# A change to a kernel

A Trainium2 kernel in raw Bass. Each change is traced through the code before it is run; then its result is given, and at the end why.

## The inputs

From the reference program:

~~~python
kernel_name = 'mk_adaln_attn_ffn_d1_seqx_r8_e214e0'
~~~

The reference program's inputs, by name, type and shape:

~~~text
x: float32 [8, 128, 512]
itok_B_0_7: int32 [8]
itok_B_0_23: int32 [8]
L0_cond_W: float32 [512, 512]
L0_cond_Wr: float32 [8, 512]
L0_cond_A: float32 [8, 16, 512]
L0_cond_B: float32 [8, 512, 16]
L0_attn_up_w: float32 [128, 512]
L0_attn_gate_w: float32 [128, 512]
L0_attn_local_point: float32 [128]
L0_attn_local_approx_output: float32 [512, 128]
L0_attn_fuse_weight: float32 [512, 128, 6]
L0_attn_discount_factor: float32 [6]
L0_attn_ffn_gate_w: float32 [1248, 512]
L0_attn_ffn_up_w: float32 [1248, 512]
L0_attn_ffn_down_w: float32 [512, 1248]
L0_cond2_W: float32 [512, 512]
L0_cond2_b: float32 [512]
L0_cond2_lora_As: float32 [32, 512, 16]
L0_cond2_lora_Bs: float32 [32, 16, 512]
L0_ffn_w1: float32 [1376, 512]
L0_ffn_w3: float32 [1376, 512]
L0_ffn_w2: float32 [512, 1376]
L0_ffn_lora_A1: float32 [16, 512]
L0_ffn_lora_B1: float32 [1376, 16]
L0_ffn_lora_A3: float32 [16, 512]
L0_ffn_lora_B3: float32 [1376, 16]
L0_ffn_lora_A2: float32 [16, 1376]
L0_ffn_lora_B2: float32 [512, 16]
~~~

## The kernel

This version passes the check below. Parts that the changes do not touch are left out, as marked.

~~~python
from contextlib import ExitStack
import concourse.bass as bass
from concourse import mybir
ALU = mybir.AluOpType
ACT = mybir.ActivationFunctionType
AX = mybir.AxisListType
F32 = mybir.dt.float32
F32R = mybir.dt.float32r
I32 = mybir.dt.int32
BF16 = mybir.dt.bfloat16
P = 128
BATCH, SEQ, D = 8, 128, 512
TOKENS = BATCH * SEQ
HALVES = 2
# ... lines 15 to 21 left out
F1, F2 = 1248, 1376
# ... lines 23 to 56 left out
BLOCKS = [(s,) + b for s in range(2)
          for b in [("u", 0), ("u", 1), ("u", 2), ("u", 3), ("u", 4), ("d", 0), ("d", 1),
                    ("u", 5), ("u", 6), ("u", 7), ("u", 8), ("d", 2), ("d", 3), ("u", 9)] + [("u", 10)] * s]
F2 = 14
LAST, END = F2 - 1, len(BLOCKS) - 1
# ... lines 62 to 92 left out
B11, B21, B22, T1, T2, T3, T4 = range(7)
B12 = T4
G_SUM, G_SPLIT = {}, {}
_sums = _splits = 0
for _s in range(2):
    for _c in range(0, TAIL, 2):
        for _k, _names in ((0, ("T1",)), (1, ("T2", "T3")), (1, ("T4",))):
# ... lines 100 to 102 left out
        for _k, _names in ((0, ("T1",)), (1, ("T2", "T3")), (1, ("B21", "B22")), (1, ("T4",))):
# ... lines 104 to 111 left out
for _what in [("block", _q) for _q in range(F2, END + 1)] + [("piece", _j) for _j in range(3)]:
# ... lines 113 to 118 left out
def build(nc, x, ids_b, slot_ids, small, pieces, parts, lora_a, lora_b, stk_up, out):
    with ExitStack() as ctx:
# ... lines 121 to 132 left out
        HF = nc.alloc_sbuf_tensor_at("HF", [P, HALVES, KC, N], F32, offset=HT_AT + T2 * 2 * SLOT_BYTES)
# ... lines 134 to 138 left out
        T = sb("T", [P, 8, N])
# ... lines 140 to 168 left out
        XS = [[HT[:, T2 + k // 2, k % 2] for k in range(KC)], [G[:, KC + k] for k in range(KC)]]
# ... lines 170 to 174 left out
        H = [[HT[:, (B11, B21)[c // 2], c % 2] for c in range(KC)], [HT[:, (B12, B22)[c // 2], c % 2] for c in range(KC)]]
        XS2 = [[HT[:, T1 + k // 2, k % 2] for k in range(KC)], [HT[:, T4, 0], HT[:, T4, 1], G[:, 10], G[:, 11]]]
# ... lines 177 to 182 left out
        HFQ = [{B11: HF[:, 0, 0:2], B21: HF[:, 0, 2:4], B12: HF[:, 1, 0:2], B22: HF[:, 1, 2:4]},
               {B11: HF2[0][:], B21: HF2[1][:], B12: HF2[2][:], B22: HF2[3][:]}]
# ... lines 185 to 221 left out
        hi_base = sem("hi_base")
# ... lines 223 to 252 left out
        t_made = sem("t_made")
# ... lines 254 to 286 left out
        def base2(h, c):
            return KC * (HALVES + h) + c + 1
        def t_count(k):
            return 6 + 3 * k
# ... lines 291 to 322 left out
        def a_wait(q):
            return {0: (res_added, 3), 1: (res_added, 5), F2: (hi_base, base2(0, 3)),
                    F2 + 1: (hi_base, base2(0, 0))}.get(q) or a_free(q - 2)
        def b_wait(q):
            return {0: (res_added, 4), 1: (res_added, 6), F2: (hi_base, base2(1, 0)),
                    F2 + 1: (hi_base, base2(1, 1))}.get(q) or b_free(q - 2)
        def c_wait(q):
            return {0: (res_added, 2), F2: (hi_base, base2(1, 2))}.get(q) or c_free(q - 1)
        def e_wait(q):
            return {0: (res_added, 1), F2: (hi_base, base2(1, 3))}.get(q) or (copied_e, q)
# ... lines 333 to 376 left out
        def _(pool):
# ... lines 378 to 391 left out
            pool.wait_ge(g_ready, G_SPLIT[0, TAIL - 1, "T4"])
# ... lines 393 to 406 left out
            for q in range(F2 + 2, END + 1):
# ... lines 408 to 411 left out
        def _(act):
# ... lines 413 to 484 left out
            def t_hi(op, src, made, count):
                act.wait_ge(t_made, made)
                copy(HT[:, op, :, 0, :], src).then_inc(hi_t, 1)
# ... lines 488 to 506 left out
            def delta_hi(q):
                n = merged_by_dma(q)
                if n == 1:
                    act.wait_ge(lora_ready, HALVES)
                else:
                    act.wait_ge(merged_in, 16 * (n - 1))
                act.wait_ge(merge_done, MERGE["block", q] + 1)
                nc.scalar.activation(delta[:], PS[:, 6:8, :].rearrange("p b n -> p (b n)"), ACT.Copy,
                                     scale=SCALING).then_inc(delta_out, 1)
# ... lines 516 to 527 left out
            def copy_ab(q):
                act.wait_ge(*b_wait(q))
                act.wait_ge(p1_done, q + 1)
                copy(bank_b(q), bank_a(q)).then_inc(copied_ab, 1)
            def copy_bc(q):
                act.wait_ge(*c_wait(q))
                act.wait_ge(p6_done, q + 1)
                copy(bank_c(q), bank_b(q)).then_inc(copied_bc, 1)
# ... lines 536 to 551 left out
            def t1_hi(s, c):
                act.wait_ge(g_summed, G_SUM[s, c, "T1"])
                copy(g_ops(s, c, B11, T1, 0), T[:, 2:7:4, :]).then_inc(hi_g, 1)
            def t23_hi(s, c):
                act.wait_ge(g_summed, G_SUM[s, c, "T2"])
                copy(g_ops(s, c, T2, 1, 0), T[:, 6:8, :]).then_inc(hi_g, 1)
            def b2_hi(s, c):
                for h in range(HALVES):
                    act.wait_ge(g_mul[h], unit(s, c) + 1)
                copy(g_ops(s, c, B21, 1, 0), T[:, 2:4, :]).then_inc(hi_g, 1)
            def t4_hi(s, c):
                act.wait_ge(g_summed, G_SUM[s, c, "T4"])
                copy(g_op(s, c, T4)[:, 0, :], T[:, 2, :]).then_inc(hi_g, 1)
            def steady(q):
# ... lines 566 to 568 left out
                if q < END:
                    part1_hi(q + 1, p4_done, q)
                copy_bc(q)
                if F2 < q <= END - 2:
                    delta_hi(q + 2)
                if q == END:
# ... lines 575 to 583 left out
                if q < END:
                    part2_hi(q + 1)
                if q == END:
# ... lines 587 to 599 left out
                if q < END:
                    copy_ab(q + 1)
# ... lines 602 to 606 left out
                if q == END:
# ... lines 608 to 610 left out
            def last(q):
                s2_hi(1)
                copy_bc(q)
# ... lines 614 to 617 left out
                block_silu(q, 0)
                tail_hi(1)
                for k in range(2):
                    w_hi(P_W2 + k, W2[k])
                block_silu(q, 1)
                for k in range(2, KC):
                    w_hi(P_W2 + k, W2[k])
                for h in range(HALVES):
                    tail_g_hi(0, C1 - 1, h)
            def tail2_hi(j):
                act.wait_ge(p4_done, END - 1)
                act.wait_ge(merged, MERGED["piece", j])
                copy(tail_w2(j)[:, 0, :], raw_slot(P_TAIL2 + j)).then_inc(hi_w, 1)
            def su_hi(q):
                act.wait_ge(su_in, 16 * (q + 1))
                if q:
                    act.wait_ge(merge_done, MERGE["block", POS[1, 2 * q - 1]] + 1)
                copy(SU[:], su_raw[:]).then_inc(hi_su, 1)
            act.wait_ge(upgate_done, 4)
            t_hi(T1, HFQ[0][B11], 1, 1)
            t_hi(T4, HFQ[0][B21], 4, 2)
            act.wait_ge(t_ready, 2)
            t_hi(T2, HFQ[0][B22], 4, 3)
            act.wait_ge(t_ready, 3)
            t_hi(T3, T[:, 6:8, :], 4, 4)
            part1_hi(0, order_done, 4)
            part2_hi(0)
            copy_ab(0)
            part1_hi(1, approx_done, 2 * KC)
            copy_e(0)
            copy_bc(0)
            part2_hi(1)
            block_silu(0, 0)
            copy_ab(1)
            block_silu(0, 1)
            for q in range(1, LAST):
                steady(q)
            last(LAST)
            def x1_hi(h):
                for c in range(KC):
                    act.wait_ge(x1_done, KC * h + c + 1)
                    copy(XS2[h][c][:, 0, :], X[:, h, c, :]).then_inc(hi_x1, 1)
            act.wait_ge(lora_a_in, 16 * BATCH)
            for h in range(HALVES):
                copy(a2_part(h, 0), a2_raw(h)).then_inc(hi_lora, 1)
            x1_hi(0)
            x1_hi(1)
            act.wait_ge(lora_b_in, 2 * 16 * BATCH)
            copy(B2S[:, :, 0, :], gb_raw).then_inc(hi_lora, 1)
            copy(B2S[TOP, :, 1, :], gb_raw[TOP]).then_inc(hi_lora, 1)
            su_hi(0)
            def low_hi(h):
                act.wait_ge(low_mul, HALVES + h + 1)
                copy(MASKED[h][:, 0, :], T[:, h, :]).then_inc(hi_low, 1)
                copy(MASKED[h][BOTTOM, 1, :], T[TOP, h, :]).then_inc(stacked_low, 1)
            def base2_out(h, c):
                act.wait_ge(base_done, base2(h, c))
                nc.scalar.activation(HFQ[1][((B11, B21), (B12, B22))[h][c // 2]][:, c % 2, :], PB[BASE2[h][c]][:], ACT.Identity,
                                     bias=sm[:, S_B2 + c:S_B2 + c + 1]).then_inc(hi_base, 1)
            def quad_hi(op, n):
                act.wait_ge(hi_base, n)
                copy(HT[:, op, :, 0, :], HFQ[1][op]).then_inc(hi_quad, 1)
            def quad_half_hi(op, k, n):
                act.wait_ge(hi_base, n)
                copy(HT[:, op, k, 0, :], HFQ[1][op][:, k, :]).then_inc(hi_quad, 1)
            def t_half_hi(op, k, src, n):
                act.wait_ge(t_made, n)
                copy(HT[:, op, k, 0, :], src).then_inc(hi_t, 1)
            low_hi(0)
            low_hi(1)
            base2_out(0, 0)
            base2_out(0, 1)
            quad_hi(B11, base2(0, 1))
            base2_out(0, 2)
            part1_hi(F2)
            part2_hi(F2)
            su_hi(1)
            base2_out(0, 3)
            quad_hi(B21, base2(0, 3))
            base2_out(1, 0)
# ... lines 698 to 721 stand in the diff
        @block.vector
        def _(dve):
            steps = [0]
            def step(ins):
                steps[0] += 1
                ins.then_inc(dve_step, 1)
                dve.wait_ge(dve_step, steps[0])
            V = nc.vector
            def lo(dst, full, hi):
                return V.tensor_tensor(dst, full, f32(hi), ALU.subtract)
            def x_lo(h, c):
                dve.wait_ge(hi_x, KC * h + c + 1)
                lo(XS[h][c][:, 1, :], X[:, h, c, :], XS[h][c][:, 0, :]).then_inc(x_ready, 1)
            def w_lo(p, dst):
                dve.wait_ge(hi_w, p + 1)
                lo(dst[:, 1, :], raw_slot(p), dst[:, 0, :]).then_inc(w_ready, 1)
            def small_col(a, n=1):
                return sm[:, a:a + n]
            full = [P, BATCH, EXPERTS]
            def over_e(ap):
                return ap.unsqueeze(2).to_broadcast(full)
            rev = small_col(S_REV, EXPERTS).unsqueeze(1).to_broadcast(full)
            def first_max(logits, m, k, one):
                step(V.tensor_reduce(col[:, m, :], logits, AX.X, ALU.max))
                step(V.tensor_tensor(eq[:, 0], logits, over_e(col[:, m, :]), ALU.is_equal))
                step(V.tensor_tensor(eq[:, 1], eq[:, 0], rev, ALU.mult))
                step(V.tensor_reduce(col[:, k, :], eq[:, 1], AX.X, ALU.max))
                step(V.tensor_tensor(one, rev, over_e(col[:, k, :]), ALU.is_equal))
            def route():
                dve.wait_ge(logits_done, 1)
                ps = PB[LOGITST][:, 0:BATCH * 2 * EXPERTS].rearrange("p (t a e) -> p t a e", t=BATCH, a=2)
                step(V.scalar_tensor_tensor(lg2[:], lang[:], LANG_BIAS, ps[:, :, 0, :], ALU.mult, ALU.add))
                V.tensor_tensor(lg[:], ps[:, :, 1, :], lg2[:], ALU.add).then_inc(logits_read, 1)
                dve.wait_ge(logits_read, 1)
                first_max(lg[:], 0, 1, one1[:])
                step(V.scalar_tensor_tensor(lg2[:], one1[:], -BIG, lg[:], ALU.mult, ALU.add))
                first_max(lg2[:], 2, 3, one2[:])
                V.tensor_tensor(col[:, 4, :], col[:, 2, :], col[:, 0, :], ALU.subtract).then_inc(gap_done, 1)
            def gates():
                dve.wait_ge(exp_done, 1)
                step(V.tensor_scalar(col[:, 6, :], col[:, 5, :], 1.0, 1.0 / SCALING, ALU.add, ALU.mult))
                step(V.reciprocal(col[:, 6, :], col[:, 6, :]))
                step(V.tensor_tensor(col[:, 7, :], col[:, 5, :], col[:, 6, :], ALU.mult))
                step(V.tensor_tensor(one1[:], one1[:], over_e(col[:, 6, :]), ALU.mult))
                step(V.tensor_tensor(one2[:], one2[:], over_e(col[:, 7, :]), ALU.mult))
                step(V.tensor_tensor(one1[:], one1[:], one2[:], ALU.add))
                for h in range(HALVES):
                    own = one1[:, TILES * h:TILES * (h + 1), :].rearrange("p t e -> p (t e)").unsqueeze(2)
                    V.tensor_copy(T[:, 4 + h, :].rearrange("p (a r) -> p a r", r=RANK),
                                  own.to_broadcast([P, TILES * EXPERTS, RANK])).then_inc(gates_done, 1)
            def gate_low(h):
                dve.wait_ge(low_done, h + 1)
                dve.wait_ge(gates_copied, h + 1)
                V.tensor_tensor(T[:, 2 + h, :], PB[LOWB[h]][:], T[:, h, :], ALU.mult).then_inc(low_mul, 1)
                dve.wait_ge(hi_low, h + 1)
                lo(GATED[h][:, 1, :], T[:, 2 + h, :], GATED[h][:, 0, :]).then_inc(low_ready, 1)
            def base_lo(h, c):
                dve.wait_ge(hi_base, KC * h + c + 1)
                lo(H[h][c][:, 1, :], PB[BASE1[h][c]][:], H[h][c][:, 0, :]).then_inc(base_ready, 1)
            V.memset(warm[:], 0.0).then_inc(warm_ready, 1)
            for kind, h, c in FIRST:
                if kind == "x":
                    x_lo(h, c)
                elif c:
                    w_lo(P_CW + c, CW[c])
                else:
                    dve.wait_ge(hi_first, 1)
                    lo(CW[0][:, 1, 0:P], raw_slot(P_CW)[:, 0:P], CW[0][:, 0, 0:P]).then_inc(first_ready, 1)
                    dve.wait_ge(hi_w, 1)
                    lo(CW[0][:, 1, P:], raw_slot(P_CW)[:, P:], CW[0][:, 0, P:]).then_inc(w_ready, 1)
                    dve.wait_ge(hi_wr, 1)
                    lo(WR[:, :, 1, :], sm[:, S_WR:S_WR + KC * EXPERTS].rearrange("p (k e) -> p k e", k=KC),
                       WR[:, :, 0, :]).then_inc(wr_ready, 1)
            dve.wait_ge(ids_in, 16)
            step(V.tensor_copy(idf[:], idb[:]))
            V.tensor_tensor(lang[:], sm[:, S_IOTA:S_IOTA + EXPERTS].unsqueeze(1).to_broadcast([P, BATCH, EXPERTS]),
                            idf[:].unsqueeze(2).to_broadcast([P, BATCH, EXPERTS]), ALU.is_equal).then_inc(lang_done, 1)
            dve.wait_ge(lang_done, 1)
            w_lo(P_CA, CA)
            w_lo(P_CB, CB)
# ... lines 802 to 855 left out
            def t_add(dst, a, b):
                V.tensor_tensor(dst, a, b, ALU.subtract).then_inc(t_made, 1)
            def t_neg(dst, a, b):
                V.scalar_tensor_tensor(dst, a, -1.0, b, ALU.mult, ALU.subtract).then_inc(t_made, 1)
            def t_lo(op, src, n):
                dve.wait_ge(hi_t, n)
                lo(HT[:, op, :, 1, :], src, HT[:, op, :, 0, :]).then_inc(t_ready, 1)
# ... lines 863 to 902 left out
                V.tensor_tensor(bank_b(q), bank_b(q), T[:, 4, :], ALU.add).then_inc(added_b, 1)
            def add_d(q):
                dve.wait_ge(p7_done, q + 1)
                V.tensor_tensor(T[:, 5, :], bank_c(q), T[:, 4, :], ALU.add).then_inc(added_d, 1)
            def g_home(s, c, h):
                return T[:, 7 if h and c < TAIL and c % 2 == 0 else 2 + h, :]
            def mul0(s, c):
                q = POS[s, c]
                dve.wait_ge(p4_done, q + 1)
                dve.wait_ge(silu[0], unit(s, c) + 1)
                if c:
                    dve.wait_ge(g_ready, G_SPLIT[s, c - 1, 1 if c > TAIL else "T4" if c % 2 == 0 else "T1"])
                V.scalar_tensor_tensor(T[:, 2, :], bank_c(q), -1.0, T[:, 0, :], ALU.mult, ALU.mult).then_inc(g_mul[0], 1)
            def mul1(s, c):
                dve.wait_ge(added_d, POS[s, c] + 1)
                dve.wait_ge(silu[1], unit(s, c) + 1)
                if c > TAIL:
                    dve.wait_ge(g_ready, G_SPLIT[s, c - 1, 1])
                V.scalar_tensor_tensor(g_home(s, c, 1), T[:, 5, :], -1.0, T[:, 1, :], ALU.mult, ALU.mult).then_inc(g_mul[1], 1)
            def t1_sum(s, c):
                dve.wait_ge(g_mul[0], unit(s, c) + 1)
                dve.wait_ge(g_mul[1], unit(s, c) + 1)
                V.tensor_tensor(T[:, 6, :], T[:, 2, :], T[:, 7, :], ALU.subtract).then_inc(g_summed, 1)
            def t23_sums(s, c):
                dve.wait_ge(g_mul[1], unit(s, c) + 1)
                dve.wait_ge(g_ready, G_SPLIT[s, c - 1, "T1"])
                V.scalar_tensor_tensor(T[:, 6, :], T[:, 6, :], -1.0, T[:, 3, :], ALU.mult, ALU.subtract)
                V.tensor_tensor(T[:, 7, :], T[:, 3, :], T[:, 7, :], ALU.subtract).then_inc(g_summed, 1)
            def t4_sum(s, c):
                dve.wait_ge(g_ready, G_SPLIT[s, c, "B21"])
                V.scalar_tensor_tensor(T[:, 2, :], T[:, 6, :], -1.0, T[:, 2, :], ALU.mult, ALU.subtract).then_inc(g_summed, 1)
            def tail_g_lo(s, c, h):
                dve.wait_ge(hi_g, G_SPLIT[s, c, h])
                lo(tail_g(s, c, h)[:, 1, :], T[:, 2 + h, :], tail_g(s, c, h)[:, 0, :]).then_inc(g_ready, 1)
            def t1_lo(s, c):
                dve.wait_ge(hi_g, G_SPLIT[s, c, "T1"])
                lo(g_ops(s, c, B11, T1, 1), T[:, 2:7:4, :], g_ops(s, c, B11, T1, 0)).then_inc(g_ready, 1)
            def t23_lo(s, c):
                dve.wait_ge(hi_g, G_SPLIT[s, c, "T2"])
                lo(g_ops(s, c, T2, 1, 1), T[:, 6:8, :], g_ops(s, c, T2, 1, 0)).then_inc(g_ready, 1)
            def b2_lo(s, c):
                dve.wait_ge(hi_g, G_SPLIT[s, c, "B21"])
                lo(g_ops(s, c, B21, 1, 1), T[:, 2:4, :], g_ops(s, c, B21, 1, 0)).then_inc(g_ready, 1)
            def t4_lo(s, c):
                dve.wait_ge(hi_g, G_SPLIT[s, c, "T4"])
                lo(g_op(s, c, T4)[:, 1, :], T[:, 2, :], g_op(s, c, T4)[:, 0, :]).then_inc(g_ready, 1)
            def x_out(q, name):
                k = number(q)
                c1, c2 = 2 * (k % 2) + q % 2, 2 * (k % 2) + 1 - q % 2
                h, c, src, done, out_n, op = {
                    "a": (0, c1, bank_a(q), p2_done, out_a, ALU.add),
                    "b": (1, c1, bank_b(q), p3_done, out_b, ALU.add),
                    "c": (0, c2, bank_c(q), p4_done, out_c, ALU.subtract),
                    "d": (1, c2, T[:, 5, :], added_d, out_d, ALU.subtract)}[name]
                dve.wait_ge(done, q + 1)
                V.tensor_tensor(X[:, h, c, :], X[:, h, c, :], src, op).then_inc(out_n, 1)
            def steady(q):
                s, c = chunk_of(q - 1)
                up = is_up(q - 1)
                odd = up and c % 2 == 1 and c < TAIL
                if not up:
                    x_out(q - 1, "c")
                else:
                    mul0(s, c)
                    if odd:
                        t23_sums(s, c)
                    elif c < TAIL:
                        t1_sum(s, c)
                if q < END:
                    sums(q + 1)
                    part1_lo(q + 1)
                else:
                    for j in range(2):
                        w_lo(P_TAIL2 + j, tail_w2(j))
                    merge_piece(2)
                if odd:
                    t23_lo(s, c)
                elif up and is_up(q) and c < TAIL:
                    t1_lo(s, c)
                add_b(q)
# ... lines 983 to 991 stand in the diff
                    t4_sum(s, c)
                    t4_lo(s, c)
                if second_down(q):
                    held = chunk_of(q - 2)
                    if held[1] == TAIL:
                        for h in range(HALVES):
                            tail_g_lo(*held, h)
                    else:
                        t1_lo(*held)
                if is_up(q):
                    mul1(s, number(q))
                else:
                    if q != LAST - 1:
                        x_out(q, "a")
                    x_out(q, "d")
                    if q == LAST - 1:
                        s13_lo()
                    else:
                        x_out(q, "b")
                if q in SU_AT:
                    su_lo(SU_AT[q])
                if q == END - 1:
                    for j in range(2):
                        merge_piece(j)
                if q == END:
                    mul0(s, c + 1)
                    w_lo(P_TAIL2 + 2, tail_w2(2))
                    for h in range(HALVES):
                        tail_g_lo(s, c + 1, h)
            def last(q):
                x_out(q - 1, "c")
                for k in range(3):
                    s2_lo(k)
                add_b(q)
                s2_lo(3)
                tail_lo(0)
                add_d(q)
                tail_lo(1)
                for k in range(2):
                    w_lo(P_W2 + k, W2[k])
                mul1(0, C1 - 1)
                mul0(0, C1 - 1)
                w_lo(P_W2 + 2, W2[2])
                for h in range(HALVES):
                    tail_g_lo(0, C1 - 1, h)
                w_lo(P_W2 + 3, W2[3])
            def s13_lo():
                dve.wait_ge(hi_w, P_S13 + 1)
                V.tensor_tensor(S13[LO_A], raw_slot(P_S13)[LO_A], f32(S13[LO_A]), ALU.subtract).then_inc(w_ready, 1)
            def s2_lo(k):
                dve.wait_ge(hi_w, P_S2 + k + 1)
                rows, cols = LO_A if k < 3 else LO_B, slice(k * D, (k + 1) * D)
                V.tensor_tensor(S2[rows, cols], raw_slot(P_S2 + k)[rows], f32(S2[rows, cols]), ALU.subtract).then_inc(w_ready, 1)
            def su_lo(q):
                dve.wait_ge(hi_su, q + 1)
                V.tensor_tensor(SU[LO_B], su_raw[LO_B], f32(SU[LO_B]), ALU.subtract).then_inc(su_ready, 1)
            def merge_block(q):
                for p in (P_ONE[q], P_TWO[q]):
                    dve.wait_ge(raw_in[SLOT[p]], raw_count(p))
                dve.wait_ge(merge_done, MERGE["block", q] + 1)
                update = PS[:, 6:8, :].rearrange("p b n -> p (b n)")
                V.scalar_tensor_tensor(merge_region(q), update, SCALING, merge_region(q), ALU.mult, ALU.add).then_inc(merged, 1)
            def merge_piece(j):
                p = P_TAIL2 + j
                dve.wait_ge(raw_in[SLOT[p]], raw_count(p))
                dve.wait_ge(merge_done, MERGE["piece", j] + 1)
                V.scalar_tensor_tensor(raw_slot(p), PB[6 + j % 2], SCALING, raw_slot(p), ALU.mult, ALU.add).then_inc(merged, 1)
            for k in range(2):
                V.tensor_tensor(HF[:, 1, 2 * k:2 * k + 2, :], f32(HT[:, (B12, B22)[k], :, 0, :]),
                                f32(HT[:, (B12, B22)[k], :, 1, :]), ALU.add).then_inc(dve_step, 1)
            steps[0] += 2
            q1 = HFQ[0]
            dve.wait_ge(dve_step, steps[0])
            t_add(q1[B11], q1[B11], q1[B12])
            t_add(T[:, 6:8, :], q1[B22], q1[B12])
            dve.wait_ge(t_made, 1)
            t_neg(q1[B22], q1[B11], q1[B22])
            dve.wait_ge(t_made, 3)
            t_neg(q1[B21], q1[B22], q1[B21])
            t_lo(T1, q1[B11], 1)
            dve.wait_ge(t_made, 4)
            t_lo(T4, q1[B21], 2)
            t_lo(T2, q1[B22], 3)
            t_lo(T3, T[:, 6:8, :], 4)
            sums(0)
            part1_lo(0)
            part2_lo(0)
            for h in range(HALVES):
                for c in range(KC):
                    dve.wait_ge(approx_done, KC * h + c + 1)
                    V.tensor_tensor(X[:, h, c, :], PB[APB[h][c]][:], X[:, h, c, :], ALU.add).then_inc(res_added, 1)
            sums(1)
            part1_lo(1)
            add_b(0)
            add_d(0)
            part2_lo(1)
            mul1(0, 0)
            for q in range(1, LAST):
                steady(q)
            last(LAST)
            def x1_add(h, c):
                dve.wait_ge(down1_done, KC * h + c + 1)
                V.tensor_tensor(X[:, h, c, :], PB[DOWNB[h][c]][:], X[:, h, c, :], ALU.add).then_inc(x1_done, 1)
            def x1_lo(h, c):
                dve.wait_ge(hi_x1, KC * h + c + 1)
                lo(XS2[h][c][:, 1, :], X[:, h, c, :], XS2[h][c][:, 0, :]).then_inc(x1_ready, 1)
            def x1(h):
                x1_add(h, 0)
                for c in range(1, KC):
                    x1_add(h, c)
                    x1_lo(h, c - 1)
                x1_lo(h, KC - 1)
            for h in range(HALVES):
                dve.wait_ge(hi_lora, h + 1)
                lo(a2_part(h, 1), a2_raw(h), a2_part(h, 0)).then_inc(lora_ready, 1)
            x1(0)
            x1(1)
            dve.wait_ge(hi_lora, HALVES + 1)
            lo(B2S[BOTTOM, :, 1, :], gb_raw[BOTTOM], B2S[BOTTOM, :, 0, :]).then_inc(lora_ready, 1)
            su_lo(0)
            def mask_low(h):
                dve.wait_ge(low_done, HALVES + h + 1)
                mask = sm[:, S_MASK:S_MASK + TILES].unsqueeze(2).to_broadcast([P, TILES, P])
                V.scalar_tensor_tensor(T[:, h, :].rearrange("p (t n) -> p t n", t=TILES),
                                       PB[LOW2B[h]][:].rearrange("p (t n) -> p t n", t=TILES), SCALING, mask,
                                       ALU.mult, ALU.mult).then_inc(low_mul, 1)
                dve.wait_ge(hi_low, HALVES + h + 1)
                lo(MASKED[h][TOP, 1, :], T[TOP, h, :], MASKED[h][TOP, 0, :]).then_inc(low_ready, 1)
            q2 = HFQ[1]
            def quad_lo(op, n):
                dve.wait_ge(hi_quad, n)
                lo(HT[:, op, :, 1, :], q2[op], HT[:, op, :, 0, :]).then_inc(base_ready, 1)
            def quad_half_lo(op, k, n):
                dve.wait_ge(hi_quad, n)
                lo(HT[:, op, k, 1, :], q2[op][:, k, :], HT[:, op, k, 0, :]).then_inc(base_ready, 1)
            def t_half_lo(op, k, src, n):
                dve.wait_ge(hi_t, n)
                lo(HT[:, op, k, 1, :], src, HT[:, op, k, 0, :]).then_inc(t_ready, 1)
            mask_low(0)
            mask_low(1)
            quad_lo(B11, 1)
            merge_block(F2)
            sums(F2)
            part1_lo(F2)
            part2_lo(F2)
            merge_block(F2 + 1)
            su_lo(1)
            quad_lo(B21, 2)
            sums(F2 + 1)
            part1_lo(F2 + 1)
# ... lines 1142 to 1161 stand in the diff
            mul1(1, 0)
            for q in range(F2 + 1, END + 1):
                steady(q)
            for n, (h, c, cols, bank) in enumerate(OUTPUTS):
                q = END - 3 if c < 2 else END - 2
                if c % 2 == q % 2:
                    dve.wait_ge((out_a, out_b)[h], outputs_ab(q))
                else:
                    dve.wait_ge((out_c, out_d)[h], outputs(q))
                dve.wait_ge(down2_done, n + 1)
                V.tensor_tensor(X[:, h, c, cols], PB[bank][:, cols], X[:, h, c, cols], ALU.add).then_inc(out_ready, 1)
        @block.tensor
        def _(pe):
            def product(o, w, xx, cols, start, stop):
                pe.matmul(o, w[:, 1, cols], xx[:, 0, :], start=start, stop=False)
                pe.matmul(o, w[:, 0, cols], xx[:, 1, :], start=False, stop=False)
                return pe.matmul(o, w[:, 0, cols], xx[:, 0, :], start=False, stop=stop)
            def more_product(o, w, xx, cols, stop):
                pe.matmul(o, w[:, 1, cols], xx[:, 0, :], start=False, stop=False, skip_group_check=True)
                pe.matmul(o, w[:, 0, cols], xx[:, 1, :], start=False, stop=False, skip_group_check=True)
                return pe.matmul(o, w[:, 0, cols], xx[:, 0, :], start=False, stop=stop, skip_group_check=True)
            def chunk(k):
                return slice(k * P, (k + 1) * P)
            def logits(h, k):
                bank, xk = PB[LOGITS[h]], XS[h][k]
                if k:
                    pe.matmul(bank[0:EXPERTS, :], WR[:, k, 0, :], xk[:, 1, :], start=False, stop=False,
                              skip_group_check=True)
                mm = pe.matmul(bank[0:2 * EXPERTS, :], WR[:, k, :, :].rearrange("p a e -> p (a e)"), xk[:, 0, :],
                               start=(k == 0), stop=(k == KC - 1))
                if k == 0:
                    pe.matmul(bank[0:EXPERTS, :], WR[:, k, 0, :], xk[:, 1, :], start=False, stop=False,
                              skip_group_check=True)
                if k == KC - 1:
                    mm.then_inc(logits_t_done, 1)
            def transpose_logits():
                for h in range(HALVES):
                    pe.wait_ge(logits_copied, HALVES)
                    for t in range(TILES):
                        a = (TILES * h + t) * 2 * EXPERTS
                        mm = pe.transpose(PB[LOGITST][:, a:a + 2 * EXPERTS], LT[:, h, chunk(t)],
                                          sm[0:2 * EXPERTS, S_ID:S_ID + 2 * EXPERTS])
                mm.then_inc(logits_done, 1)
            def low_rank(h, w, bank, ready, count, between=None):
                for k in range(KC):
                    if k == KC - 1 and between:
                        between()
                    pe.wait_ge(ready, count(h, k))
                    mm = product(PB[bank][:], w, XS[h][k], chunk(k), k == 0, k == KC - 1)
                mm.then_inc(low_done, 1)
            def base(xs, banks, ws, p0, frees):
                for k in range(KC):
                    pe.wait_ge(w_ready, p0 + k + 1)
                    for o in range(KC):
                        if k == 0 and frees[o] is not None:
                            pe.wait_ge(*frees[o])
                        product(PB[banks[o]][:], ws[k], xs[k], chunk(o), k == 0, False)
            def add_low(h, banks, w, low, n):
                pe.wait_ge(low_ready, n)
                for o in range(KC):
                    product(PB[banks[o]][:], w, low, chunk(o), False, True).then_inc(base_done, 1)
            def transpose_gates(h):
                pe.wait_ge(gates_done, h + 1)
                for t in range(TILES):
                    mm = pe.transpose(PB[GATEST[h]][:, chunk(t)], T[:, 4 + h, chunk(t)], sm[:, S_ID:S_ID + P])
                mm.then_inc(gates_t_done, 1)
            pe.wait_ge(warm_ready, 1)
            for _ in range(WARM):
                pe.matmul(PB[LOGITS[1]][:, 0:P], warm[:], warm[:], start=True, stop=True)
            def first_product():
                bank = PB[BASE1[0][0]]
                pe.wait_ge(hi_x, 1)
                pe.wait_ge(hi_first, 1)
                pe.matmul(bank, CW[0][:, 0, chunk(0)], XS[0][0][:, 0, :], start=True, stop=False)
                pe.wait_ge(x_ready, 1)
                pe.matmul(bank, CW[0][:, 0, chunk(0)], XS[0][0][:, 1, :], start=False, stop=False)
                pe.wait_ge(first_ready, 1)
                pe.matmul(bank, CW[0][:, 1, chunk(0)], XS[0][0][:, 0, :], start=False, stop=False)
            def base_0(k, between=None):
                if k:
# ... lines 1242 to 1314 left out
            def operand_ready(q, which, name):
# ... lines 1316 to 1319 left out
                if not is_up(q):
                    s, n = chunk_of(q)
                    pe.wait_ge(g_ready, G_SPLIT[s, 4 * (n // 2) + (2 if name == "T1" else 3), name])
            def p1(q):
                pe.wait_ge(w_ready, P_ONE[q] + 1)
                pe.wait_ge(*a_wait(q))
                operand_ready(q, "p1", "T1")
                product_of(q, "A11", B11, bank_a(q), True).then_inc(p1_done, 1)
            def p5(q):
                pe.wait_ge(w_ready, P_TWO[q] + 1)
                pe.wait_ge(*e_wait(q))
                operand_ready(q, "p5", "T1")
                product_of(q, "S1", T1, bank_e(q), True).then_inc(p5_done, 1)
            def p6(q):
                pe.wait_ge(w_ready, P_TWO[q] + 1)
                pe.wait_ge(copied_ab, q + 1)
                operand_ready(q, "p6", "T2")
                product_of(q, "S2", T2, bank_b(q), False).then_inc(p6_done, 1)
            def p2(q):
                pe.wait_ge(w_ready, P_TWO[q] + 1)
                pe.wait_ge(copied_ab, q + 1)
                operand_ready(q, "p2", "B21")
                product_of(q, "A12", B21, bank_a(q), False).then_inc(p2_done, 1)
            def p7(q):
                pe.wait_ge(copied_bc, q + 1)
                operand_ready(q, "p7", "T3")
                product_of(q, "S3", T3, bank_c(q), False).then_inc(p7_done, 1)
            def p3(q):
                pe.wait_ge(added_b, q + 1)
                operand_ready(q, "p3", "B22")
                product_of(q, "S4", B22, bank_b(q), False).then_inc(p3_done, 1)
            def p4(q):
                pe.wait_ge(added_d, q + 1)
                operand_ready(q, "p4", "T4")
                product_of(q, "A22", T4, bank_c(q), False).then_inc(p4_done, 1)
            def block(q):
                p6(q)
                if F2 < q <= END - 2:
                    merge_block(q + 2)
                if q == END - 1:
                    merge_piece(0)
                    merge_piece(1)
                if q == END:
# ... lines 1363 to 1367 left out
                if q < END and q != LAST:
# ... lines 1369 to 1472 left out
            base2_chunk(1, 2, hi_base, base2(0, 2))
            add_low2(1, 2)
            base2_chunk(1, 3, hi_base, base2(0, 1))
# ... lines 1476 to 1486 left out
            for q in range(F2 + 1, END + 1):
                block(q)
            def last_free(n):
                return [(merged, MERGED["piece", 1]), a_free(END - 1), b_free(END - 1), (merged, MERGED["piece", 2]),
                        (copied_e, END + 1), a_free(END), b_free(END), c_free(END), (out_ready, 1)][n]
# ... lines 1492 to 1599 left out
~~~

## The check

Each version is built for the chip and then run in the instruction-level simulator with its race detector on. The run must end, and the outputs must be finite and agree with the reference within bounds. A version can fail by a data race, a semaphore race, a deadlock, NaN or inf, wrong values, a read of memory that it has not written, or a refusal by the build. The simulator fills memory that was never written with NaN and refuses most reads of bytes that still belong to an earlier tile.

## Change 1, to the kernel above

~~~diff
--- before.py
+++ after.py
@@ -698,24 +698,22 @@
             part1_hi(F2 + 1)
             part2_hi(F2 + 1)
             base2_out(1, 1)
+            delta_hi(F2 + 2)
+            base2_out(1, 2)
             t_hi(T1, HFQ[1][B11], 5, 5)
-            delta_hi(F2 + 2)
-            for k in range(2):
-                base2_out(1, 2 + k)
-                if k:
-                    copy_ab(F2)
-                else:
-                    quad_half_hi(B22, k, base2(1, 2 + k))
-                t_half_hi(T2, k, T[:, 6 + k, :], t_count(k))
-                if k:
-                    copy_ab(F2 + 1)
-                t_half_hi(T3, k, HFQ[1][B12][:, k, :], t_count(k) + 1)
-                if k:
-                    quad_half_hi(B22, k, base2(1, 2 + k))
-            t_hi(T4, HFQ[1][B21], 11, 10)
+            quad_half_hi(B22, 0, base2(1, 2))
+            t_half_hi(T2, 0, T[:, 6, :], t_count(0))
+            base2_out(1, 3)
+            t_half_hi(T3, 0, HFQ[1][B12][:, 0, :], t_count(0) + 1)
+            copy_ab(F2)
+            copy_ab(F2 + 1)
+            t_half_hi(T2, 1, T[:, 7, :], t_count(1))
+            t_half_hi(T3, 1, HFQ[1][B12][:, 1, :], t_count(1) + 1)
+            quad_half_hi(B22, 1, base2(1, 3))
             copy_e(F2)
+            t_hi(T4, HFQ[1][B21], t_count(1) + 2, 10)
+            copy_bc(F2)
             block_silu(F2, 0)
-            copy_bc(F2)
             block_silu(F2, 1)
             for q in range(F2 + 1, END + 1):
                 steady(q)
@@ -983,9 +981,10 @@
                 if odd:
                     b2_lo(s, c)
                 if q == END:
-                    for h in range(HALVES):
-                        tail_g_lo(s, c, h)
+                    tail_g_lo(s, c, 0)
                 add_d(q)
+                if q == END:
+                    tail_g_lo(s, c, 1)
                 if q < END:
                     part2_lo(q + 1)
                 if odd:
@@ -1142,20 +1141,24 @@
             part2_lo(F2 + 1)
             dve.wait_ge(hi_base, base2(1, 1))
             t_add(q2[B11], q2[B11], q2[B12])
-            t_lo(T1, q2[B11], 5)
-            for k in range(2):
-                n = t_count(k)
+            def t_sums(k):
                 dve.wait_ge(hi_base, base2(1, 2 + k))
                 t_neg(T[:, 6 + k, :], q2[B11][:, k, :], q2[B22][:, k, :])
                 t_add(q2[B12][:, k, :], q2[B22][:, k, :], q2[B12][:, k, :])
-                if k == 0:
-                    quad_half_lo(B22, k, 3)
-                t_half_lo(T2, k, T[:, 6 + k, :], 6 + 2 * k)
-                dve.wait_ge(t_made, n)
+            def t4_half_sum(k):
+                dve.wait_ge(t_made, t_count(k))
                 t_neg(q2[B21][:, k, :], T[:, 6 + k, :], q2[B21][:, k, :])
-                t_half_lo(T3, k, q2[B12][:, k, :], 7 + 2 * k)
-                if k:
-                    quad_half_lo(B22, k, 4)
+            t_sums(0)
+            t4_half_sum(0)
+            t_lo(T1, q2[B11], 5)
+            quad_half_lo(B22, 0, 3)
+            t_half_lo(T2, 0, T[:, 6, :], 6)
+            t_sums(1)
+            t_half_lo(T3, 0, q2[B12][:, 0, :], 7)
+            t_half_lo(T2, 1, T[:, 7, :], 8)
+            t4_half_sum(1)
+            t_half_lo(T3, 1, q2[B12][:, 1, :], 9)
+            quad_half_lo(B22, 1, 4)
             t_lo(T4, q2[B21], 10)
             add_b(F2)
             add_d(F2)
~~~

### Trace

1. Hunks in diff order.
 - ACT tail prologue: reorders `base2_out(1,2)`, `base2_out(1,3)`, the T1/T2/T3/T4 high copies, both B22 halves, `copy_ab(F2)`, `copy_ab(F2 + 1)`, `delta_hi(F2 + 2)`. Semaphores: hi_base, hi_t, hi_quad, copied_ab, delta_out.
 - ACT: `copy_bc(F2)` moves ahead of `block_silu(F2, 0)`. Semaphore: copied_bc.
 - DVE `steady(END)`: `tail_g_lo(s, c, 1)` moves behind `add_d(q)`. It touches T[3] and g_ready.
 - DVE tail prologue: the loop becomes `t_sums` and `t4_half_sum`. `t_lo(T1, q2[B11], 5)` moves behind the first three half sums. It touches q2[B11], q2[B12], q2[B21], q2[B22], T[6], T[7], t_made, t_ready and base_ready.

2. t_made numbering. The first phase makes four increments. In the tail, `t_add(q2[B11], ...)` makes 5. `t_sums(0)` makes 6 (T[6]) and 7 (q2[B12] half 0), and `t4_half_sum(0)` makes 8. `t_sums(1)` makes 9 and 10, and `t4_half_sum(1)` makes 11. `t_count(0)` is 6 and `t_count(1)` is 9. ACT waits 5 for T1, 6 for T2 half 0, 7 for T3 half 0, 9 for T2 half 1, 10 for T3 half 1, and 9 + 2 = 11 for T4. Every threshold names its own producer.

3. hi_t numbering. ACT issues T1 (5), T2 half 0 (6), T3 half 0 (7), T2 half 1 (8), T3 half 1 (9), T4 (10). DVE waits 5, 6, 7, 8, 9, 10 for the same operands, in that order. t_ready therefore rises in the old order, and PE counts keep their meaning.

4. hi_quad and base_ready. B11 is 1, B21 is 2, B22 half 0 is 3 and half 1 is 4 on ACT. DVE `quad_half_lo(B22, 0, 3)` and `quad_half_lo(B22, 1, 4)` agree, and base_ready keeps its order.

5. In-place overwrites. q2[B21] half 0 is now rewritten earlier. Its ACT reader is `quad_hi(B21, ...)`, covered by the hi_quad 2 wait in `quad_lo(B21, 2)`, which DVE issued before. q2[B11] had its high copy read under hi_quad 1. q2[B12] is not a quad operand copied by ACT; ACT reads it only at t_made 7 and 10, after the write. Against ACT's reads these hazards close.

6. Which semaphore orders the new first read of q2[B11]? The DVE sequence is now:
 `t_add(q2[B11], q2[B11], q2[B12])`, incrementing t_made to 5;
 `dve.wait_ge(hi_base, base2(1, 2))`;
 `t_neg(T[:, 6, :], q2[B11][:, 0, :], q2[B22][:, 0, :])`.
 The second instruction reads bytes the first writes. Before the change, `t_lo(T1, q2[B11], 5)` stood between them. Its `dve.wait_ge(hi_t, 5)` could pass only after ACT's `t_hi(T1, HFQ[1][B11], 5, 5)`, which itself had waited for t_made 5. That chain covered the write's completion, and it is now behind the read.

7. Can hi_base at base2(1,2) stand in for it? base2(1,2) = 4·(2+1)+2+1 = 15. The increment comes from ACT's `base2_out(1, 2)`. ACT before it runs `base2_out(1, 1)` and `delta_hi(F2 + 2)`; the old `t_hi(T1, ..., 5, 5)`, which held ACT for t_made 5, has moved below `base2_out(1, 2)`. `delta_hi` waits on merged_in or lora_ready and on merge_done, and `base2_out` waits on base_done. None of these is t_made. The left-out PE lines feed merge_done and base_done. Could they wait on a DVE signal that follows the `t_add`? The next signals DVE raises after t_made 5 come from the `t_neg` itself and later work, so a PE wait on those would block rather than order. Only a wait on t_made itself would help, and no printed PE line has one.

8. Does the engine queue suffice? The Trainium skill on VectorE states that the DRAIN after each op does not make a same-engine read-after-write safe, and that consecutive ops with no semaphore were measured reading stale data. The page's cases are a per-partition scalar and the tail of a tile, but its rule, that the DRAIN does not make a same-engine read-after-write safe, is general. The kernel follows that: the first-phase code has `dve.wait_ge(t_made, 1)` before `t_neg(q1[B22], q1[B11], ...)`, `step` waits on every op, and `mul1` waits on added_d, an increment made by DVE itself. The sequence in step 6 has no such wait.

9. Half 1. `t_sums(1)` comes after `t_lo(T1, q2[B11], 5)`, so q2[B11] is complete by then. `t4_half_sum(0)` waits t_made 6 before reading T[6], and `t4_half_sum(1)` waits 9 for T[7]. Of the reads of q2[B11], only the half-0 one is exposed.

10. Cycles among ACT, DVE and PE. `t_half_hi(T2, 0, ...)` waits t_made 6, which needs hi_base 15, already produced. `base2_out(1, 3)` then produces 16, which `t_sums(1)` needs. DVE's T1 low waits hi_t 5, and ACT's `t_hi(T1)` stands ahead of `quad_half_hi(B22, 0)`, but the first hunk's line shows it straight after `base2_out(1, 2)` through the context; its order is T1, then B22 half 0, T2 half 0, which matches DVE. `copy_ab(F2 + 1)` now precedes T2 half 1; whether PE asks for that half before `p1(F2 + 1)` lies in left-out lines, so it stays a small open risk.

11. `copy_bc(F2)` before the silu needs p6_done and copied_ab, with T1 and T2 highs already issued. At END, `tail_g_lo(1, 9, 1)` reads T[3], while `add_d` reads bank_c and T[4] and writes T[5]. No overlap, and g_ready order is unchanged.

12. Weighing. The counts hold, and so do the overwrites against ACT's reads. The unordered write and read of q2[B11] half 0 by two consecutive DVE operations exists on every schedule, independent of timing, and a race detector that requires completion ordering would flag it. The deadlock candidate in step 10 is only possible and rests on unseen lines. The forecast is a data race on q2[B11] at `t_sums(0)`.

Verdict before the run: it fails with a data race (chance of passing: 8 in 100).

### Result

The version failed with a data race.

~~~text
RaceCondition: Single-core race (core 0)
READ(HF25_52) without proper synchronization with prior op WRITE(HF25_52) which is DVE instruction #307, but this READ is only synchronized with DVE instructions through #304.
Prior Instruction I-2204 : DVE TensorTensor wait:S[hi_base]>=14 out=[dt.float32@HF25_52_set:[[1024, 128], [1, 1024]]] in=[dt.float32@HF25_52_set:[[1024, 128], [1, 1024]], dt.float32@HF29_54_set:[[1024, 128], [1, 1024]]] op=AluOpType.subtract  update:S[t_made]++1
Current Instruction I-2206 : DVE TensorScalarPtr wait:S[hi_base]>=15 out=[dt.float32@T_set+3072:[[4096, 128], [1, 512]]] in=[dt.float32@HF25_52_set:[[1024, 128], [1, 512]], -1, dt.float32@HF28_55_set:[[1024, 128], [1, 512]]] op0=AluOpType.mult reverse0=False op1=AluOpType.subtract reverse1=False apply_transpose=False is_tensor_scalar_addr=False is_scalar_tensor_tensor=True is_tensor_tensor_scan=False negate_second_output=False  update:S[t_made]++1
~~~

## Trying a fix

Steps 6 to 8 found this fault: `HF25_52` is q2[B11], I-2204 (DVE #307) is the `t_add` that makes `t_made` 5, and I-2206 is the half-0 `t_neg`, waiting only for `hi_base` 15 and ordered through #304. DVE must wait for `t_made` 5.

~~~diff
--- before.py
+++ after.py
@@ -1142,4 +1142,5 @@
             dve.wait_ge(hi_base, base2(1, 1))
             t_add(q2[B11], q2[B11], q2[B12])
+            dve.wait_ge(t_made, 5)
             def t_sums(k):
                 dve.wait_ge(hi_base, base2(1, 2 + k))
~~~

The wait names the increment of the `t_add` itself, the fifth of `t_made`, so q2[B11] is complete before either half is read. No count changes, and the wait cannot block, since its producer is already issued on DVE and needs nothing later. The new order of ACT stays. A remaining risk is `copy_ab(F2 + 1)` ahead of T2 half 1, if left-out PE lines ask for that half first; the old order around T3 makes this unlikely. Chance of passing: 88 in 100.

The patched version passed the check.

The pass confirms that the wait on `t_made` 5 closes the race, and that the new ACT and DVE order runs without deadlock in the simulator; the patched version was not run on a chip. The patch cures the fault. The forecast's remark on `copy_ab(F2 + 1)` was a guess at left-out PE lines. No hunk was tested alone.

## Why change 1 failed

A DVE instruction that reads what an earlier DVE instruction wrote needs a wait or an explicit drain that proves the write complete. The check enforces this, and the Trainium skill on VectorE states that the DRAIN after an operation does not make such a read safe; a semaphore is one of the remedies it lists. In the passing kernel the hi_t 5 wait in `t_lo(T1, q2[B11], 5)` gave the proof, and the hi_base 15 wait gave it too, since ACT's `t_hi(T1, ..., 5, 5)`, which waits for t_made 5, stood ahead of `base2_out(1, 2)`. Harm on a chip is unclear: the skill measured stale per-partition scalars and a stale tail of about 32 bf16 columns, while this reader takes the first half of the fp32 rows.

The trace in hindsight. Steps 6 and 7 decided it, and they hold. Step 8 rightly noted that the measured stale cases are a scalar and a tile's tail, so it supports the rule and not proven damage. Step 10 left `copy_ab(F2 + 1)` ahead of T2 half 1 open on left-out PE lines; the patched version passes with that order, so no deadlock arises in the simulator. Step 7 also touched left-out PE lines, and the message confirms that they supply no ordering for this read.

To carry over. When a same-engine consumer is moved ahead of another instruction, check whether that instruction's wait on another engine was the only proof that the producer had completed. A wait on a different semaphore counts only if at least one increment that it cannot pass without is itself ordered after that producer's completion.
